# A change to a kernel

A Trainium2 kernel in Tile for eight cores. Each change is traced through the code before it is run; then its result is given, and at the end why.

## The inputs

From the reference program:

~~~python
kernel_name = 'mk_xattn_ffn_d1_seqx_r8_828e6c'
~~~

The reference program's inputs, by name, type and shape, before any split over the cores:

~~~text
x: bfloat16 [64, 128, 128]
ctx_768: bfloat16 [64, 77, 96]
L0_xattn_q_w: bfloat16 [128, 128]
L0_xattn_q_b: bfloat16 [128]
L0_xattn_kv_w: bfloat16 [96, 256]
L0_xattn_kv_b: bfloat16 [256]
L0_xattn_proj_w: bfloat16 [128, 128]
L0_xattn_proj_b: bfloat16 [128]
L0_ffn_gamma: bfloat16 [128]
L0_ffn_beta: bfloat16 [128]
L0_ffn_router_w: bfloat16 [8, 128]
L0_ffn_W1: bfloat16 [8, 128, 512]
L0_ffn_W2: bfloat16 [8, 512, 128]
~~~

## The kernel

This version passes the check below.

~~~python
import numpy as np
from concourse import mybir, bass
import concourse.tile as tile
SH = ("core_a", "core_b", "hbm")
def input_shard_spec():
    return {"x": (SH, None, None), "ctx_768": (SH, None, None)}
def kernel(tc, ins, outs):
    nc = tc.nc
    bf = mybir.dt.bfloat16
    f32 = mybir.dt.float32
    AF = mybir.ActivationFunctionType
    OP = mybir.AluOpType
    AX = mybir.AxisListType
    x, ctx = ins["x"], ins["ctx_768"]
    out = outs[0]
    B, N, D, M, C, H, E, F = 8, 128, 128, 77, 96, 16, 8, 512
    scale = 8.0 ** -0.5
    p = np.arange(128)
    mk = np.zeros((128, 4 + 4 * M), np.float32)
    for j in range(4):
        mk[:, j] = ((p // 8) % 4 == j)
        mk[:, 4 + j * M:4 + (j + 1) * M] = ((p % 32) == j)[:, None]
    mk_d = nc.inline_tensor(mk)
    from contextlib import ExitStack
    with ExitStack() as st:
        cp = st.enter_context(tc.sbuf_pool(name="cp", bufs=1))
        wk = st.enter_context(tc.sbuf_pool(name="wk", bufs=2))
        ps = st.enter_context(tc.psum_pool(name="ps", bufs=1))
        def pA(name):
            return ps.tile([128, 2, 512], f32, name=name, tag="A", bufs=3)
        def pS(name, tag, dt=f32):
            return ps.tile([128, 512 if dt == f32 else 1024], dt, name=name, tag=tag, bufs=1)
        xs = cp.tile([128, B, D], bf, name="xs")
        cs = cp.tile([M, B, C], bf, name="cs")
        qw = cp.tile([D, D], bf, name="qw")
        kvw = cp.tile([C + 1, 2 * D], bf, name="kvw")
        cols = cp.tile([128, 3], bf, name="cols")
        mkt = cp.tile([128, 4 + 4 * M], bf, name="mkt")
        pb = cp.tile([128, D], bf, name="pb")
        pw = cp.tile([D, D], bf, name="pw")
        rw = cp.tile([E, D], bf, name="rw")
        w1 = cp.tile([D, E, F], bf, name="w1")
        w2 = cp.tile([128, E, 4, D], bf, name="w2")
        xr = x[:, :, :].rearrange("b n d -> n b d")
        cr = ctx[:, :, :].rearrange("b m c -> m b c")
        w1r = ins["L0_ffn_W1"][:, :, :].rearrange("e d f -> d e f")
        w2r = ins["L0_ffn_W2"][:, :, :].rearrange("e (c f) d -> f e c d", f=128)
        nc.sync.dma_start(out=xs[:, 0:2], in_=xr[:, 0:2])
        nc.scalar.dma_start(out=cs[:, 0:4], in_=cr[:, 0:4])
        nc.sync.dma_start(out=kvw[0:C], in_=ins["L0_xattn_kv_w"][:, :])
        nc.scalar.dma_start(out=kvw[C:C + 1], in_=ins["L0_xattn_kv_b"][:].unsqueeze(0))
        nc.sync.dma_start(out=qw[:], in_=ins["L0_xattn_q_w"][:, :])
        nc.scalar.dma_start(out=cols[:, 0:1], in_=ins["L0_xattn_q_b"][:].unsqueeze(1))
        nc.gpsimd.dma_start(out=mkt[:], in_=mk_d[:, :])
        nc.sync.dma_start(out=xs[:, 2:8], in_=xr[:, 2:8])
        nc.sync.dma_start(out=cs[:, 4:8], in_=cr[:, 4:8])
        nc.sync.dma_start(out=cols[:, 1:2], in_=ins["L0_ffn_gamma"][:].unsqueeze(1))
        nc.sync.dma_start(out=cols[:, 2:3], in_=ins["L0_ffn_beta"][:].unsqueeze(1))
        nc.sync.dma_start(out=pb[:], in_=ins["L0_xattn_proj_b"][:].unsqueeze(0).to_broadcast([128, D]))
        nc.sync.dma_start(out=pw[:], in_=ins["L0_xattn_proj_w"][:, :])
        nc.sync.dma_start(out=rw[:], in_=ins["L0_ffn_router_w"][:, :])
        for e0 in range(0, E, 4):
            nc.sync.dma_start(out=w1[:, e0:e0 + 4], in_=w1r[:, e0:e0 + 4])
            for e in range(e0, e0 + 4):
                nc.sync.dma_start(out=w2[:, e], in_=w2r[:, e])
        idf = cp.tile([128, 128], f32, name="idf")
        nc.gpsimd.memset(idf[:], 0.0)
        nc.gpsimd.affine_select(out=idf[:], in_=idf[:], compare_op=OP.not_equal, fill=1.0, base=0,
                                pattern=[[-1, 128]], channel_multiplier=1)
        idb = cp.tile([128, 128], bf, name="idb")
        nc.gpsimd.tensor_copy(idb[:], idf[:])
        nh = cp.tile([128, 4], f32, name="nh")
        nc.gpsimd.memset(nh[:], -0.5)
        dummy = cp.tile([128, 1], f32, name="dummy")
        nc.scalar.activation(dummy[:], nh[:, 0:1], AF.Exp)
        ctxT = cp.tile([C + 1, B * M], bf, name="ctxT")
        nc.gpsimd.memset(ctxT[C:C + 1, :], 1.0)
        qbs = cp.tile([128, 1], f32, name="qbs")
        nc.gpsimd.tensor_scalar(qbs[:], cols[:, 0:1], scale, None, op0=OP.mult)
        mkf = cp.tile([128, 4], f32, name="mkf")
        nc.gpsimd.tensor_copy(mkf[:], mkt[:, 0:4])
        v9 = cp.tile([M, B, H, 9], bf, name="v9")
        nc.gpsimd.memset(v9[:, :, :, 8:9], 1.0)
        mx = cp.tile([128, 2, 4, 32], bf, name="mx")
        nc.gpsimd.memset(mx[:], 0.0)
        ebase = cp.tile([128, 4 * E], f32, name="ebase")
        nc.gpsimd.memset(ebase[:], float(np.exp(1.0 / 1.5)))
        st1 = cp.tile([128, B, 6], f32, name="st1")
        mv1 = cp.tile([128, B, 2], f32, name="mv1")
        r1 = cp.tile([128, B], f32, name="r1")
        xn = cp.tile([128, B, D], bf, name="xn")
        xnT = cp.tile([D, B * N], bf, name="xnT")
        qT = cp.tile([128, B * N], bf, name="qT")
        kT = cp.tile([128, B, M], bf, name="kT")
        kb = cp.tile([128, B, 4, M], bf, name="kb")
        def stage_ln(g):
            pr = slice(2 * g, 2 * g + 2)
            for b in (2 * g, 2 * g + 1):
                nc.vector.bn_stats(st1[:, b], xs[:, b])
                nc.vector.bn_aggr(mv1[:, b], st1[:, b])
            nc.vector.tensor_scalar(r1[:, pr], mv1[:, pr, 1], 1e-5, None, op0=OP.add)
            nc.gpsimd.tensor_tensor(r1[:, pr], r1[:, pr], nh[:, 0:2], op=OP.pow)
            for b in (2 * g, 2 * g + 1):
                nc.vector.tensor_scalar(xn[:, b], xs[:, b], mv1[:, b, 0:1], r1[:, b:b + 1], op0=OP.subtract, op1=OP.mult)
        def stage_q(g, tag):
            tp = pS("tp", tag, bf)
            for i in range(2):
                nc.tensor.transpose(tp[:, i * 128:(i + 1) * 128], xn[:, 2 * g + i], idb[:])
            cols_ = slice(g * 256, (g + 1) * 256)
            nc.scalar.copy(xnT[:, cols_], tp[:, 0:256])
            qp = pS("qp", tag)
            nc.tensor.matmul(qp[:, 0:256], lhsT=qw[:], rhs=xnT[:, cols_], start=True, stop=True)
            nc.scalar.activation(qT[:, cols_], qp[:, 0:256], AF.Identity, bias=qbs[:, 0:1], scale=scale)
        def stage_kv(g, tags, eng):
            ctp = pS("ctp", tags[0], bf)
            for b in range(4):
                nc.tensor.transpose(ctp[0:C, b * 78:b * 78 + M], cs[:, 4 * g + b], idb[0:M, 0:M])
            nc.vector.tensor_copy(ctxT[0:C, g * 4 * M:(g + 1) * 4 * M].rearrange("c (b m) -> c b m", m=M),
                                  ctp[0:C, 0:312].rearrange("c (b m) -> c b m", m=78)[:, :, 0:M])
            kp = pS("kp", tags[1])
            nc.tensor.matmul(kp[:, 0:4 * M], lhsT=kvw[:, 0:D], rhs=ctxT[:, g * 4 * M:(g + 1) * 4 * M], start=True, stop=True)
            nc.vector.tensor_copy(kT[:, 4 * g:4 * g + 4], kp[:, 0:4 * M].rearrange("p (b m) -> p b m", m=M))
            for j in range(4):
                eng.tensor_scalar(kb[:, 4 * g:4 * g + 4, j], kT[:, 4 * g:4 * g + 4], mkf[:, j:j + 1], None, op0=OP.mult)
            vp = pS("vp", tags[0])
            for b in range(4):
                nc.tensor.matmul(vp[0:M, b * 128:(b + 1) * 128], lhsT=ctxT[:, (4 * g + b) * M:(4 * g + b + 1) * M],
                                 rhs=kvw[:, D:2 * D], start=True, stop=True)
            nc.scalar.copy(v9[:, 4 * g:4 * g + 4, :, 0:8], vp[0:M, :].rearrange("m (b h d) -> m b h d", h=H, d=8))
        xb = cp.tile([128, B, D], f32, name="xb")
        x1 = cp.tile([128, B, D], f32, name="x1")
        st2 = cp.tile([128, B, 6], f32, name="st2")
        mv2 = cp.tile([128, B, 2], f32, name="mv2")
        ra = cp.tile([128, B, 4], f32, name="ra")
        zs = cp.tile([128, B, D], f32, name="zs")
        res = cp.tile([128, B, D], f32, name="res")
        nbf = cp.tile([D, B * N], bf, name="nbf")
        lg = cp.tile([128, B, E], f32, name="lg")
        S_of, nm_of, P_of, O_of, on_of, ot_of, nf_of = {}, {}, {}, {}, {}, {}, {}
        def s_mm(b, u):
            S = pA("S")
            S_of[b, u] = S
            for gg in range(2):
                g = 2 * u + gg
                nc.tensor.matmul(S[:, gg, 0:4 * M], lhsT=qT[32 * g:32 * g + 32, b * 128:(b + 1) * 128],
                                 rhs=kb[32 * g:32 * g + 32, b].rearrange("p j m -> p (j m)"), start=True, stop=True)
            nc.vector.tensor_reduce(mx[:, b % 2, 2 * u:2 * u + 2, 0:4], S[:, :, 0:4 * M].rearrange("p g (j m) -> p g j m", m=M),
                                    op=OP.max, axis=AX.X, negate=True)
        def nm_t(b):
            S = S_of[b, 1]
            nc.tensor.matmul(S[:, 1, 320:448], lhsT=mx[:, b % 2].rearrange("p g j -> p (g j)"), rhs=idb[:], start=True, stop=True)
            nm = wk.tile([128, 128], bf, name="nm")
            nc.scalar.copy(nm[:], S[:, 1, 320:448])
            nm_of[b] = nm
        def t_mm(b, u):
            T = pA("T")
            bs = slice(b * 128, (b + 1) * 128)
            nm = nm_of[b]
            for j in range(4):
                for gg in range(2):
                    g = 2 * u + gg
                    nc.tensor.matmul(T[0:M, gg, j * 128:(j + 1) * 128], lhsT=kb[32 * g:32 * g + 32, b, j],
                                     rhs=qT[32 * g:32 * g + 32, bs], start=True, stop=False)
                for gg in range(2):
                    g = 2 * u + gg
                    nc.tensor.matmul(T[0:M, gg, j * 128:(j + 1) * 128], lhsT=mkt[32 * g:32 * g + 32, 4 + j * M:4 + (j + 1) * M],
                                     rhs=nm[32 * g:32 * g + 32, :], start=False, stop=True)
            P = wk.tile([M, 2, 512], bf, name="P", bufs=3)
            nc.scalar.activation(P[:], T[0:M], AF.Exp)
            P_of[b, u] = P
        def pv(b, u):
            if u == 0:
                O_of[b] = pS("O", "O")
            O, P = O_of[b], P_of[b, u]
            for gg in range(2):
                for j in range(4):
                    h = (2 * u + gg) * 4 + j
                    nc.tensor.matmul(O[:, h * 9:(h + 1) * 9], lhsT=P[:, gg, j * 128:(j + 1) * 128], rhs=v9[:, b, h],
                                     start=True, stop=True)
        def norm(b):
            Ov = O_of[b][:, 0:144].rearrange("p (h d) -> p h d", d=9)
            rec = wk.tile([128, H, 1], f32, name="rec")
            nc.vector.reciprocal(rec[:], Ov[:, :, 8:9])
            on = wk.tile([128, H, 8], bf, name="on")
            nc.vector.tensor_tensor(on[:], Ov[:, :, 0:8], rec[:].to_broadcast([128, H, 8]), op=OP.mult)
            on_of[b] = on
        def o_t(b):
            otp = pS("otp", "M", bf)
            nc.tensor.transpose(otp[:, 0:128], on_of[b][:].rearrange("p h d -> p (h d)"), idb[:])
            ot = wk.tile([128, 128], bf, name="ot")
            nc.scalar.copy(ot[:], otp[:, 0:128])
            ot_of[b] = ot
        def proj(b):
            pp = pS("pp", "M")
            nc.tensor.matmul(pp[:, 0:128], lhsT=ot_of[b][:], rhs=pw[:], start=True, stop=True)
            nc.vector.tensor_tensor(x1[:, b], pp[:, 0:128], xb[:, b], op=OP.add)
            nc.vector.bn_stats(st2[:, b], x1[:, b])
            nc.vector.bn_aggr(mv2[:, b], st2[:, b])
            nc.gpsimd.tensor_scalar(ra[:, b, 0:1], mv2[:, b, 1:2], 1e-5, None, op0=OP.add)
            nc.gpsimd.tensor_scalar(ra[:, b, 1:2], mv2[:, b, 1:2], 1.0 + 1e-5, 1e-10, op0=OP.mult, op1=OP.add)
            nc.gpsimd.tensor_tensor(ra[:, b, 2:4], ra[:, b, 0:2], nh[:, 0:2], op=OP.pow)
        def zscale(b):
            nc.vector.tensor_scalar(zs[:, b], x1[:, b], mv2[:, b, 0:1], ra[:, b, 3:4], op0=OP.subtract, op1=OP.mult)
            z = wk.tile([128, D], f32, name="z")
            nc.gpsimd.tensor_scalar(z[:], x1[:, b], mv2[:, b, 0:1], ra[:, b, 2:3], op0=OP.subtract, op1=OP.mult)
            nc.gpsimd.tensor_tensor(res[:, b], z[:], x1[:, b], op=OP.add)
        def z_t(b):
            ztp = pS("ztp", "M")
            nc.tensor.transpose(ztp[:, 0:128], zs[:, b], idf[:])
            nc.scalar.activation(nbf[:, b * 128:(b + 1) * 128], ztp[:, 0:128], AF.Identity, scale=gam, bias=bet)
            nf = wk.tile([128, 128], f32, name="nf")
            nc.vector.tensor_scalar(nf[:], ztp[:, 0:128], gam, bet, op0=OP.mult, op1=OP.add)
            nf_of[b] = nf
        m8 = cp.tile([128, B, 8], f32, name="m8")
        def logit(b):
            lp = pS("lp", "M")
            nc.tensor.matmul(lp[:, 0:E], lhsT=nf_of[b][:], rhs=rwT[:], start=True, stop=True)
            nc.vector.tensor_copy(lg[:, b], lp[:, 0:E])
            nc.vector.max(m8[:, b], lg[:, b])
        le = cp.tile([128, B, E], f32, name="le")
        sm = cp.tile([128, B, 1], f32, name="sm")
        sel = cp.tile([128, B, E], f32, name="sel")
        wd = cp.tile([128, B, E], f32, name="wd")
        def router(g):
            q = slice(4 * g, 4 * g + 4)
            nc.gpsimd.tensor_tensor(le[:, q], lg[:, q], m8[:, q, 0:1].to_broadcast([128, 4, E]), op=OP.subtract)
            nc.gpsimd.tensor_tensor(le[:, q], ebase[:].rearrange("p (b e) -> p b e", e=E), le[:, q], op=OP.pow)
            nc.vector.tensor_tensor(sel[:, q], lg[:, q], m8[:, q, 1:2].to_broadcast([128, 4, E]), op=OP.is_ge)
            nc.vector.tensor_reduce(sm[:, q], le[:, q], op=OP.add, axis=AX.X)
            nc.vector.reciprocal(sm[:, q], sm[:, q])
            nc.vector.tensor_tensor(sel[:, q], sel[:, q], sm[:, q].to_broadcast([128, 4, E]), op=OP.mult)
            nc.vector.tensor_tensor(wd[:, q], le[:, q], sel[:, q], op=OP.mult)
        every = cp.tile([128, 2, 8, 512], bf, name="every")
        yb = cp.tile([128, 2, 512], bf, name="yb")
        hs_of = {}
        def mm1(g, e):
            hs = wk.tile([128, 4, 512], bf, name="hs", bufs=3)
            for c2 in range(2):
                hp = pA("hp")
                for c in range(2):
                    nc.tensor.matmul(hp[:, c], lhsT=w1[:, e, (2 * c2 + c) * 128:(2 * c2 + c + 1) * 128],
                                     rhs=nbf[:, g * 512:(g + 1) * 512], start=True, stop=True)
                nc.scalar.activation(hs[:, 2 * c2:2 * c2 + 2], hp[:], AF.Silu)
            hs_of[g, e] = hs
        def mm2(g, e):
            hs = hs_of[g, e]
            yp = pS("yp", "MO"[e % 2])
            for t in range(4):
                for c in range(4):
                    nc.tensor.matmul(yp[:, t * 128:(t + 1) * 128], lhsT=hs[:, c, t * 128:(t + 1) * 128], rhs=w2[:, e, c],
                                     start=(c == 0), stop=(c == 3))
            for t in range(4):
                b = 4 * g + t
                o = res[:, b] if e < E - 1 else yb[:, g, t * 128:(t + 1) * 128]
                nc.vector.scalar_tensor_tensor(o, yp[:, t * 128:(t + 1) * 128], wd[:, b, e:e + 1], res[:, b], op0=OP.mult, op1=OP.add)
        def finish(g):
            with tc.collective(replica_groups=[list(range(8))], shared_outs=[every[:, g]], sems=1) as cc:
                inc = cc.remote_dma_broadcast_einops(every[:, g], yb[:, g], remote_sem=cc.sems[0], repeat="R p f -> S p R f")
                cc.wait_inc(cc.sems[0], inc, acquire=[every[:, g]])
            ov = out[:, :, :].rearrange("(r b) n d -> b n r d", r=8)
            for t in range(4):
                eng = nc.sync if t % 2 == 0 else nc.scalar
                eng.dma_start(out=ov[4 * g + t], in_=every[:, g, :, t * 128:(t + 1) * 128])
        stage_ln(0)
        stage_kv(0, "OM", nc.vector)
        stage_q(0, "O")
        s_mm(0, 0)
        s_mm(0, 1)
        stage_ln(1)
        nm_t(0)
        s_mm(1, 0)
        colf = cp.tile([128, 3], f32, name="colf")
        nc.gpsimd.tensor_copy(colf[:], cols[:])
        gam, bet = colf[:, 1:2], colf[:, 2:3]
        nc.gpsimd.tensor_tensor(xb[:], xs[:], pb[:].unsqueeze(1).to_broadcast([128, B, D]), op=OP.add)
        rwf = cp.tile([E, D], f32, name="rwf")
        rwT = cp.tile([D, E], f32, name="rwT")
        for b in range(B + 1):
            if b < B:
                t_mm(b, 0)
            if b + 1 < B:
                s_mm(b + 1, 1)
            if b > 0:
                pv(b - 1, 1)
                norm(b - 1)
            if b > 1:
                zscale(b - 2)
            if b == 0:
                stage_q(1, "M")
            if b == 1:
                stage_q(2, "M")
            if b == 3:
                stage_q(3, "M")
            if b < B:
                t_mm(b, 1)
            if b + 1 < B:
                nm_t(b + 1)
            if b > 1:
                z_t(b - 2)
            if b + 2 < B:
                s_mm(b + 2, 0)
            if b > 0:
                o_t(b - 1)
            if b < B:
                pv(b, 0)
            if b > 1:
                logit(b - 2)
            if b > 0:
                proj(b - 1)
            if b == 0:
                stage_ln(2)
                nc.gpsimd.tensor_copy(rwf[:], rw[:])
                rp = pS("rp", "M")
                nc.tensor.transpose(rp[:, 0:E], rwf[:], idf[0:E, 0:E])
                nc.vector.tensor_copy(rwT[:], rp[:, 0:E])
            if b == 1:
                stage_kv(1, "MM", nc.gpsimd)
                stage_ln(3)
            if b == 5:
                router(0)
        zscale(B - 1)
        mm1(0, 0)
        z_t(B - 1)
        mm1(0, 1)
        logit(B - 1)
        router(1)
        seq = [(g, e) for g in range(2) for e in range(E)]
        for k in range(2, len(seq) + 2):
            if k < len(seq):
                mm1(*seq[k])
            mm2(*seq[k - 2])
            if seq[k - 2][1] == E - 1:
                finish(seq[k - 2][0])
~~~

## The check

Each version is built for the chip and then run in the instruction-level simulator with its race detector on. The run must end, and the outputs must be finite and agree with the reference within bounds. A version can fail by a data race, a semaphore race, a deadlock, NaN or inf, wrong values, a read of memory that it has not written, or a refusal by the build. The simulator fills memory that was never written with NaN and refuses most reads of bytes that still belong to an earlier tile. Tile gives a tile its slot at its first write; tiles of one tag take their slots in the order in which the code first writes them, while other ready work may be reordered; a deadlock over slots is found when the kernel is built.

## Change 1, to the kernel above

~~~diff
--- before.py
+++ after.py
@@ -1,4 +1,5 @@
 import numpy as np
+import ml_dtypes
 from concourse import mybir, bass
 import concourse.tile as tile
 SH = ("core_a", "core_b", "hbm")
@@ -16,16 +17,22 @@
     B, N, D, M, C, H, E, F = 8, 128, 128, 77, 96, 16, 8, 512
     scale = 8.0 ** -0.5
     p = np.arange(128)
-    mk = np.zeros((128, 4 + 4 * M), np.float32)
+    mk = np.zeros((128, 4 * M + 128), np.float32)
+    mf = np.zeros((128, 4 + 128), np.float32)
     for j in range(4):
-        mk[:, j] = ((p // 8) % 4 == j)
-        mk[:, 4 + j * M:4 + (j + 1) * M] = ((p % 32) == j)[:, None]
-    mk_d = nc.inline_tensor(mk)
+        mk[:, j * M:(j + 1) * M] = ((p % 32) == j)[:, None]
+        mf[:, j] = ((p // 8) % 4 == j)
+    mk[:, 4 * M:] = np.eye(128)
+    mf[:, 4:] = np.eye(128)
+    mk_d = nc.inline_tensor(mk.astype(ml_dtypes.bfloat16))
+    mf_d = nc.inline_tensor(mf)
     from contextlib import ExitStack
     with ExitStack() as st:
         cp = st.enter_context(tc.sbuf_pool(name="cp", bufs=1))
         wk = st.enter_context(tc.sbuf_pool(name="wk", bufs=2))
         ps = st.enter_context(tc.psum_pool(name="ps", bufs=1))
+        ET = mybir.EngineType
+        st.enter_context(tc.manual_schedule(engines={ET.PE, ET.Activation, ET.DVE, ET.Pool, ET.SP}))
         def pA(name):
             return ps.tile([128, 2, 512], f32, name=name, tag="A", bufs=3)
         def pS(name, tag, dt=f32):
@@ -35,7 +42,8 @@
         qw = cp.tile([D, D], bf, name="qw")
         kvw = cp.tile([C + 1, 2 * D], bf, name="kvw")
         cols = cp.tile([128, 3], bf, name="cols")
-        mkt = cp.tile([128, 4 + 4 * M], bf, name="mkt")
+        mkt = cp.tile([128, 4 * M + 128], bf, name="mkt")
+        mft = cp.tile([128, 4 + 128], f32, name="mft")
         pb = cp.tile([128, D], bf, name="pb")
         pw = cp.tile([D, D], bf, name="pw")
         rw = cp.tile([E, D], bf, name="rw")
@@ -47,44 +55,39 @@
         w2r = ins["L0_ffn_W2"][:, :, :].rearrange("e (c f) d -> f e c d", f=128)
         nc.sync.dma_start(out=xs[:, 0:2], in_=xr[:, 0:2])
         nc.scalar.dma_start(out=cs[:, 0:4], in_=cr[:, 0:4])
-        nc.sync.dma_start(out=kvw[0:C], in_=ins["L0_xattn_kv_w"][:, :])
+        nc.sync.dma_start(out=mkt[:], in_=mk_d[:, :])
+        nc.scalar.dma_start(out=kvw[0:C], in_=ins["L0_xattn_kv_w"][:, :])
+        nc.sync.dma_start(out=qw[:], in_=ins["L0_xattn_q_w"][:, :])
         nc.scalar.dma_start(out=kvw[C:C + 1], in_=ins["L0_xattn_kv_b"][:].unsqueeze(0))
-        nc.sync.dma_start(out=qw[:], in_=ins["L0_xattn_q_w"][:, :])
-        nc.scalar.dma_start(out=cols[:, 0:1], in_=ins["L0_xattn_q_b"][:].unsqueeze(1))
-        nc.gpsimd.dma_start(out=mkt[:], in_=mk_d[:, :])
         nc.sync.dma_start(out=xs[:, 2:8], in_=xr[:, 2:8])
+        nc.scalar.dma_start(out=mft[:], in_=mf_d[:, :])
+        nc.sync.dma_start(out=cols[:, 0:1], in_=ins["L0_xattn_q_b"][:].unsqueeze(1))
         nc.sync.dma_start(out=cs[:, 4:8], in_=cr[:, 4:8])
+        nc.sync.dma_start(out=pw[:], in_=ins["L0_xattn_proj_w"][:, :])
+        nc.sync.dma_start(out=pb[:], in_=ins["L0_xattn_proj_b"][:].unsqueeze(0).to_broadcast([128, D]))
         nc.sync.dma_start(out=cols[:, 1:2], in_=ins["L0_ffn_gamma"][:].unsqueeze(1))
         nc.sync.dma_start(out=cols[:, 2:3], in_=ins["L0_ffn_beta"][:].unsqueeze(1))
-        nc.sync.dma_start(out=pb[:], in_=ins["L0_xattn_proj_b"][:].unsqueeze(0).to_broadcast([128, D]))
-        nc.sync.dma_start(out=pw[:], in_=ins["L0_xattn_proj_w"][:, :])
         nc.sync.dma_start(out=rw[:], in_=ins["L0_ffn_router_w"][:, :])
         for e0 in range(0, E, 4):
             nc.sync.dma_start(out=w1[:, e0:e0 + 4], in_=w1r[:, e0:e0 + 4])
             for e in range(e0, e0 + 4):
                 nc.sync.dma_start(out=w2[:, e], in_=w2r[:, e])
-        idf = cp.tile([128, 128], f32, name="idf")
-        nc.gpsimd.memset(idf[:], 0.0)
-        nc.gpsimd.affine_select(out=idf[:], in_=idf[:], compare_op=OP.not_equal, fill=1.0, base=0,
-                                pattern=[[-1, 128]], channel_multiplier=1)
-        idb = cp.tile([128, 128], bf, name="idb")
-        nc.gpsimd.tensor_copy(idb[:], idf[:])
+        idb = mkt[:, 4 * M:4 * M + 128]
+        idf = mft[:, 4:132]
         nh = cp.tile([128, 4], f32, name="nh")
         nc.gpsimd.memset(nh[:], -0.5)
         dummy = cp.tile([128, 1], f32, name="dummy")
         nc.scalar.activation(dummy[:], nh[:, 0:1], AF.Exp)
+        mx = cp.tile([128, 3, 4, 32], bf, name="mx")
         ctxT = cp.tile([C + 1, B * M], bf, name="ctxT")
-        nc.gpsimd.memset(ctxT[C:C + 1, :], 1.0)
+        v9 = cp.tile([M, B, H, 9], bf, name="v9")
+        ebase = cp.tile([128, 4 * E], f32, name="ebase")
         qbs = cp.tile([128, 1], f32, name="qbs")
-        nc.gpsimd.tensor_scalar(qbs[:], cols[:, 0:1], scale, None, op0=OP.mult)
-        mkf = cp.tile([128, 4], f32, name="mkf")
-        nc.gpsimd.tensor_copy(mkf[:], mkt[:, 0:4])
-        v9 = cp.tile([M, B, H, 9], bf, name="v9")
-        nc.gpsimd.memset(v9[:, :, :, 8:9], 1.0)
-        mx = cp.tile([128, 2, 4, 32], bf, name="mx")
-        nc.gpsimd.memset(mx[:], 0.0)
-        ebase = cp.tile([128, 4 * E], f32, name="ebase")
-        nc.gpsimd.memset(ebase[:], float(np.exp(1.0 / 1.5)))
+        colf = cp.tile([128, 2], f32, name="colf")
+        gam, bet = colf[:, 0:1], colf[:, 1:2]
+        rwf = cp.tile([E, D], f32, name="rwf")
+        rwT = cp.tile([D, E], f32, name="rwT")
+        xb = cp.tile([128, B, D], f32, name="xb")
         st1 = cp.tile([128, B, 6], f32, name="st1")
         mv1 = cp.tile([128, B, 2], f32, name="mv1")
         r1 = cp.tile([128, B], f32, name="r1")
@@ -93,45 +96,50 @@
         qT = cp.tile([128, B * N], bf, name="qT")
         kT = cp.tile([128, B, M], bf, name="kT")
         kb = cp.tile([128, B, 4, M], bf, name="kb")
-        def stage_ln(g):
+        def ln_stats(g):
             pr = slice(2 * g, 2 * g + 2)
             for b in (2 * g, 2 * g + 1):
                 nc.vector.bn_stats(st1[:, b], xs[:, b])
                 nc.vector.bn_aggr(mv1[:, b], st1[:, b])
             nc.vector.tensor_scalar(r1[:, pr], mv1[:, pr, 1], 1e-5, None, op0=OP.add)
             nc.gpsimd.tensor_tensor(r1[:, pr], r1[:, pr], nh[:, 0:2], op=OP.pow)
+        def ln_apply(g):
             for b in (2 * g, 2 * g + 1):
                 nc.vector.tensor_scalar(xn[:, b], xs[:, b], mv1[:, b, 0:1], r1[:, b:b + 1], op0=OP.subtract, op1=OP.mult)
-        def stage_q(g, tag):
+        def q_t(g, tag):
             tp = pS("tp", tag, bf)
             for i in range(2):
-                nc.tensor.transpose(tp[:, i * 128:(i + 1) * 128], xn[:, 2 * g + i], idb[:])
+                nc.tensor.transpose(tp[:, i * 128:(i + 1) * 128], xn[:, 2 * g + i], idb)
+            nc.scalar.copy(xnT[:, g * 256:(g + 1) * 256], tp[:, 0:256])
+        def q_mm(g, tag):
             cols_ = slice(g * 256, (g + 1) * 256)
-            nc.scalar.copy(xnT[:, cols_], tp[:, 0:256])
             qp = pS("qp", tag)
             nc.tensor.matmul(qp[:, 0:256], lhsT=qw[:], rhs=xnT[:, cols_], start=True, stop=True)
             nc.scalar.activation(qT[:, cols_], qp[:, 0:256], AF.Identity, bias=qbs[:, 0:1], scale=scale)
-        def stage_kv(g, tags, eng):
-            ctp = pS("ctp", tags[0], bf)
-            for b in range(4):
-                nc.tensor.transpose(ctp[0:C, b * 78:b * 78 + M], cs[:, 4 * g + b], idb[0:M, 0:M])
-            nc.vector.tensor_copy(ctxT[0:C, g * 4 * M:(g + 1) * 4 * M].rearrange("c (b m) -> c b m", m=M),
-                                  ctp[0:C, 0:312].rearrange("c (b m) -> c b m", m=78)[:, :, 0:M])
-            kp = pS("kp", tags[1])
-            nc.tensor.matmul(kp[:, 0:4 * M], lhsT=kvw[:, 0:D], rhs=ctxT[:, g * 4 * M:(g + 1) * 4 * M], start=True, stop=True)
-            nc.vector.tensor_copy(kT[:, 4 * g:4 * g + 4], kp[:, 0:4 * M].rearrange("p (b m) -> p b m", m=M))
+        def c_t(g, tag):
+            ctp = pS("ctp", tag, bf)
+            for i in range(2):
+                nc.tensor.transpose(ctp[0:C, i * 78:i * 78 + M], cs[:, 2 * g + i], idb[0:M, 0:M])
+            nc.vector.tensor_copy(ctxT[0:C, g * 2 * M:(g + 1) * 2 * M].rearrange("c (b m) -> c b m", m=M),
+                                  ctp[0:C, 0:156].rearrange("c (b m) -> c b m", m=78)[:, :, 0:M])
+        def k_mm(g, tag):
+            kp = pS("kp", tag)
+            nc.tensor.matmul(kp[:, 0:2 * M], lhsT=kvw[:, 0:D], rhs=ctxT[:, g * 2 * M:(g + 1) * 2 * M], start=True, stop=True)
+            kv_ = kT[:, 2 * g:2 * g + 2]
+            nc.vector.tensor_copy(kv_, kp[:, 0:2 * M].rearrange("p (b m) -> p b m", m=M))
             for j in range(4):
-                eng.tensor_scalar(kb[:, 4 * g:4 * g + 4, j], kT[:, 4 * g:4 * g + 4], mkf[:, j:j + 1], None, op0=OP.mult)
-            vp = pS("vp", tags[0])
-            for b in range(4):
-                nc.tensor.matmul(vp[0:M, b * 128:(b + 1) * 128], lhsT=ctxT[:, (4 * g + b) * M:(4 * g + b + 1) * M],
+                nc.vector.tensor_scalar(kb[:, 2 * g:2 * g + 2, j], kv_, mft[:, j:j + 1], None, op0=OP.mult)
+        def v_mm(g, tag):
+            vp = pS("vp", tag)
+            for i in range(2):
+                nc.tensor.matmul(vp[0:M, i * 128:(i + 1) * 128], lhsT=ctxT[:, (2 * g + i) * M:(2 * g + i + 1) * M],
                                  rhs=kvw[:, D:2 * D], start=True, stop=True)
-            nc.scalar.copy(v9[:, 4 * g:4 * g + 4, :, 0:8], vp[0:M, :].rearrange("m (b h d) -> m b h d", h=H, d=8))
-        xb = cp.tile([128, B, D], f32, name="xb")
+            nc.scalar.copy(v9[:, 2 * g:2 * g + 2, :, 0:8], vp[0:M, 0:256].rearrange("m (b h d) -> m b h d", h=H, d=8))
         x1 = cp.tile([128, B, D], f32, name="x1")
         st2 = cp.tile([128, B, 6], f32, name="st2")
         mv2 = cp.tile([128, B, 2], f32, name="mv2")
-        ra = cp.tile([128, B, 4], f32, name="ra")
+        va = cp.tile([128, 4, 2, 2], f32, name="va")
+        ra = cp.tile([128, 4, 2, 2], f32, name="ra")
         zs = cp.tile([128, B, D], f32, name="zs")
         res = cp.tile([128, B, D], f32, name="res")
         nbf = cp.tile([D, B * N], bf, name="nbf")
@@ -144,11 +152,13 @@
                 g = 2 * u + gg
                 nc.tensor.matmul(S[:, gg, 0:4 * M], lhsT=qT[32 * g:32 * g + 32, b * 128:(b + 1) * 128],
                                  rhs=kb[32 * g:32 * g + 32, b].rearrange("p j m -> p (j m)"), start=True, stop=True)
-            nc.vector.tensor_reduce(mx[:, b % 2, 2 * u:2 * u + 2, 0:4], S[:, :, 0:4 * M].rearrange("p g (j m) -> p g j m", m=M),
+        def s_max(b, u):
+            S = S_of[b, u]
+            nc.vector.tensor_reduce(mx[:, b % 3, 2 * u:2 * u + 2, 0:4], S[:, :, 0:4 * M].rearrange("p g (j m) -> p g j m", m=M),
                                     op=OP.max, axis=AX.X, negate=True)
         def nm_t(b):
             S = S_of[b, 1]
-            nc.tensor.matmul(S[:, 1, 320:448], lhsT=mx[:, b % 2].rearrange("p g j -> p (g j)"), rhs=idb[:], start=True, stop=True)
+            nc.tensor.matmul(S[:, 1, 320:448], lhsT=mx[:, b % 3].rearrange("p g j -> p (g j)"), rhs=idb, start=True, stop=True)
             nm = wk.tile([128, 128], bf, name="nm")
             nc.scalar.copy(nm[:], S[:, 1, 320:448])
             nm_of[b] = nm
@@ -163,68 +173,85 @@
                                      rhs=qT[32 * g:32 * g + 32, bs], start=True, stop=False)
                 for gg in range(2):
                     g = 2 * u + gg
-                    nc.tensor.matmul(T[0:M, gg, j * 128:(j + 1) * 128], lhsT=mkt[32 * g:32 * g + 32, 4 + j * M:4 + (j + 1) * M],
+                    nc.tensor.matmul(T[0:M, gg, j * 128:(j + 1) * 128], lhsT=mkt[32 * g:32 * g + 32, j * M:(j + 1) * M],
                                      rhs=nm[32 * g:32 * g + 32, :], start=False, stop=True)
             P = wk.tile([M, 2, 512], bf, name="P", bufs=3)
             nc.scalar.activation(P[:], T[0:M], AF.Exp)
             P_of[b, u] = P
         def pv(b, u):
-            if u == 0:
-                O_of[b] = pS("O", "O")
-            O, P = O_of[b], P_of[b, u]
+            if b % 2 == 0 and u == 0:
+                O_of[b // 2] = pS("O", "O")
+            O, P = O_of[b // 2], P_of[b, u]
             for gg in range(2):
                 for j in range(4):
                     h = (2 * u + gg) * 4 + j
-                    nc.tensor.matmul(O[:, h * 9:(h + 1) * 9], lhsT=P[:, gg, j * 128:(j + 1) * 128], rhs=v9[:, b, h],
+                    c0 = (b % 2) * 144 + h * 9
+                    nc.tensor.matmul(O[:, c0:c0 + 9], lhsT=P[:, gg, j * 128:(j + 1) * 128], rhs=v9[:, b, h],
                                      start=True, stop=True)
-        def norm(b):
-            Ov = O_of[b][:, 0:144].rearrange("p (h d) -> p h d", d=9)
-            rec = wk.tile([128, H, 1], f32, name="rec")
+            for i in range(0):
+                nc.tensor.matmul(O[:, 288:512], lhsT=idb, rhs=xs[:].rearrange("p b d -> p (b d)")[:, 0:224], start=True, stop=True)
+        def norm(p):
+            Ov = O_of[p][:, 0:288].rearrange("p (h d) -> p h d", d=9)
+            rec = wk.tile([128, 2 * H, 1], f32, name="rec")
             nc.vector.reciprocal(rec[:], Ov[:, :, 8:9])
-            on = wk.tile([128, H, 8], bf, name="on")
-            nc.vector.tensor_tensor(on[:], Ov[:, :, 0:8], rec[:].to_broadcast([128, H, 8]), op=OP.mult)
-            on_of[b] = on
-        def o_t(b):
+            on = wk.tile([128, 2 * H, 8], bf, name="on")
+            nc.vector.tensor_tensor(on[:], Ov[:, :, 0:8], rec[:].to_broadcast([128, 2 * H, 8]), op=OP.mult)
+            on_of[p] = on
+        def o_t(p):
             otp = pS("otp", "M", bf)
-            nc.tensor.transpose(otp[:, 0:128], on_of[b][:].rearrange("p h d -> p (h d)"), idb[:])
-            ot = wk.tile([128, 128], bf, name="ot")
-            nc.scalar.copy(ot[:], otp[:, 0:128])
-            ot_of[b] = ot
-        def proj(b):
+            on = on_of[p][:].rearrange("p h d -> p (h d)")
+            for i in range(2):
+                nc.tensor.transpose(otp[:, i * 128:(i + 1) * 128], on[:, i * 128:(i + 1) * 128], idb)
+            ot = wk.tile([128, 256], bf, name="ot")
+            nc.scalar.copy(ot[:], otp[:, 0:256])
+            ot_of[p] = ot
+        def proj(p):
+            pr = slice(2 * p, 2 * p + 2)
             pp = pS("pp", "M")
-            nc.tensor.matmul(pp[:, 0:128], lhsT=ot_of[b][:], rhs=pw[:], start=True, stop=True)
-            nc.vector.tensor_tensor(x1[:, b], pp[:, 0:128], xb[:, b], op=OP.add)
-            nc.vector.bn_stats(st2[:, b], x1[:, b])
-            nc.vector.bn_aggr(mv2[:, b], st2[:, b])
-            nc.gpsimd.tensor_scalar(ra[:, b, 0:1], mv2[:, b, 1:2], 1e-5, None, op0=OP.add)
-            nc.gpsimd.tensor_scalar(ra[:, b, 1:2], mv2[:, b, 1:2], 1.0 + 1e-5, 1e-10, op0=OP.mult, op1=OP.add)
-            nc.gpsimd.tensor_tensor(ra[:, b, 2:4], ra[:, b, 0:2], nh[:, 0:2], op=OP.pow)
-        def zscale(b):
-            nc.vector.tensor_scalar(zs[:, b], x1[:, b], mv2[:, b, 0:1], ra[:, b, 3:4], op0=OP.subtract, op1=OP.mult)
-            z = wk.tile([128, D], f32, name="z")
-            nc.gpsimd.tensor_scalar(z[:], x1[:, b], mv2[:, b, 0:1], ra[:, b, 2:3], op0=OP.subtract, op1=OP.mult)
-            nc.gpsimd.tensor_tensor(res[:, b], z[:], x1[:, b], op=OP.add)
-        def z_t(b):
+            for i in range(2):
+                nc.tensor.matmul(pp[:, i * 128:(i + 1) * 128], lhsT=ot_of[p][:, i * 128:(i + 1) * 128], rhs=pw[:], start=True, stop=True)
+            nc.vector.tensor_tensor(x1[:, pr], pp[:, 0:256].rearrange("p (b d) -> p b d", d=D), xb[:, pr], op=OP.add)
+            for b in (2 * p, 2 * p + 1):
+                nc.vector.bn_stats(st2[:, b], x1[:, b])
+                nc.vector.bn_aggr(mv2[:, b], st2[:, b])
+            nc.vector.tensor_scalar(va[:, p, :, 0], mv2[:, pr, 1], 1e-5, None, op0=OP.add)
+            nc.vector.tensor_scalar(va[:, p, :, 1], mv2[:, pr, 1], 1.0 + 1e-5, 1e-10, op0=OP.mult, op1=OP.add)
+            nc.gpsimd.tensor_tensor(ra[:, p].rearrange("p b k -> p (b k)"), va[:, p].rearrange("p b k -> p (b k)"), nh[:], op=OP.pow)
+            for i in range(2):
+                b = 2 * p + i
+                z = wk.tile([128, D], f32, name="z")
+                nc.gpsimd.tensor_scalar(z[:], x1[:, b], mv2[:, b, 0:1], ra[:, p, i, 0:1], op0=OP.subtract, op1=OP.mult)
+                nc.gpsimd.tensor_tensor(res[:, b], z[:], x1[:, b], op=OP.add)
+        def zscale(p):
+            for i in range(2):
+                b = 2 * p + i
+                nc.vector.tensor_scalar(zs[:, b], x1[:, b], mv2[:, b, 0:1], ra[:, p, i, 1:2], op0=OP.subtract, op1=OP.mult)
+        def z_t(p):
             ztp = pS("ztp", "M")
-            nc.tensor.transpose(ztp[:, 0:128], zs[:, b], idf[:])
-            nc.scalar.activation(nbf[:, b * 128:(b + 1) * 128], ztp[:, 0:128], AF.Identity, scale=gam, bias=bet)
-            nf = wk.tile([128, 128], f32, name="nf")
-            nc.vector.tensor_scalar(nf[:], ztp[:, 0:128], gam, bet, op0=OP.mult, op1=OP.add)
-            nf_of[b] = nf
+            for i in range(2):
+                nc.tensor.transpose(ztp[:, i * 128:(i + 1) * 128], zs[:, 2 * p + i], idf)
+            nf = wk.tile([128, 256], f32, name="nf")
+            nc.vector.tensor_scalar(nf[:], ztp[:, 0:256], gam, bet, op0=OP.mult, op1=OP.add)
+            nc.scalar.copy(nbf[:, p * 256:(p + 1) * 256], nf[:])
+            nf_of[p] = nf
         m8 = cp.tile([128, B, 8], f32, name="m8")
-        def logit(b):
+        def logit(p):
             lp = pS("lp", "M")
-            nc.tensor.matmul(lp[:, 0:E], lhsT=nf_of[b][:], rhs=rwT[:], start=True, stop=True)
-            nc.vector.tensor_copy(lg[:, b], lp[:, 0:E])
-            nc.vector.max(m8[:, b], lg[:, b])
+            for i in range(2):
+                nc.tensor.matmul(lp[:, i * E:(i + 1) * E], lhsT=nf_of[p][:, i * 128:(i + 1) * 128], rhs=rwT[:], start=True, stop=True)
+            nc.vector.tensor_copy(lg[:, 2 * p:2 * p + 2], lp[:, 0:2 * E].rearrange("p (b e) -> p b e", e=E))
+            for b in (2 * p, 2 * p + 1):
+                nc.vector.max(m8[:, b], lg[:, b])
         le = cp.tile([128, B, E], f32, name="le")
         sm = cp.tile([128, B, 1], f32, name="sm")
         sel = cp.tile([128, B, E], f32, name="sel")
         wd = cp.tile([128, B, E], f32, name="wd")
-        def router(g):
+        def router_a(g):
             q = slice(4 * g, 4 * g + 4)
             nc.gpsimd.tensor_tensor(le[:, q], lg[:, q], m8[:, q, 0:1].to_broadcast([128, 4, E]), op=OP.subtract)
             nc.gpsimd.tensor_tensor(le[:, q], ebase[:].rearrange("p (b e) -> p b e", e=E), le[:, q], op=OP.pow)
+        def router_b(g):
+            q = slice(4 * g, 4 * g + 4)
             nc.vector.tensor_tensor(sel[:, q], lg[:, q], m8[:, q, 1:2].to_broadcast([128, 4, E]), op=OP.is_ge)
             nc.vector.tensor_reduce(sm[:, q], le[:, q], op=OP.add, axis=AX.X)
             nc.vector.reciprocal(sm[:, q], sm[:, q])
@@ -244,7 +271,7 @@
             hs_of[g, e] = hs
         def mm2(g, e):
             hs = hs_of[g, e]
-            yp = pS("yp", "MO"[e % 2])
+            yp = pS("yp", "OM"[e % 2])
             for t in range(4):
                 for c in range(4):
                     nc.tensor.matmul(yp[:, t * 128:(t + 1) * 128], lhsT=hs[:, c, t * 128:(t + 1) * 128], rhs=w2[:, e, c],
@@ -261,73 +288,108 @@
             for t in range(4):
                 eng = nc.sync if t % 2 == 0 else nc.scalar
                 eng.dma_start(out=ov[4 * g + t], in_=every[:, g, :, t * 128:(t + 1) * 128])
-        stage_ln(0)
-        stage_kv(0, "OM", nc.vector)
-        stage_q(0, "O")
+        ln_stats(0)
+        nc.gpsimd.memset(ctxT[C:C + 1, :], 1.0)
+        c_t(0, "O")
+        ln_apply(0)
+        q_t(0, "M")
+        k_mm(0, "O")
+        nc.gpsimd.tensor_scalar(qbs[:], cols[:, 0:1], scale, None, op0=OP.mult)
+        q_mm(0, "M")
+        nc.gpsimd.memset(mx[:], 0.0)
+        nc.gpsimd.memset(v9[:, :, :, 8:9], 1.0)
         s_mm(0, 0)
         s_mm(0, 1)
-        stage_ln(1)
+        v_mm(0, "O")
+        s_max(0, 0)
+        s_mm(1, 0)
+        s_max(0, 1)
         nm_t(0)
-        s_mm(1, 0)
-        colf = cp.tile([128, 3], f32, name="colf")
-        nc.gpsimd.tensor_copy(colf[:], cols[:])
-        gam, bet = colf[:, 1:2], colf[:, 2:3]
-        nc.gpsimd.tensor_tensor(xb[:], xs[:], pb[:].unsqueeze(1).to_broadcast([128, B, D]), op=OP.add)
-        rwf = cp.tile([E, D], f32, name="rwf")
-        rwT = cp.tile([D, E], f32, name="rwT")
+        ln_stats(1)
+        s_max(1, 0)
+        s_mm(1, 1)
+        c_t(1, "O")
+        ln_apply(1)
+        nc.gpsimd.tensor_copy(colf[:], cols[:, 1:3])
+        nc.gpsimd.tensor_copy(rwf[:], rw[:])
         for b in range(B + 1):
+            if b + 1 < B:
+                if b == 0:
+                    s_max(1, 1)
+                nm_t(b + 1)
             if b < B:
                 t_mm(b, 0)
-            if b + 1 < B:
-                s_mm(b + 1, 1)
-            if b > 0:
-                pv(b - 1, 1)
-                norm(b - 1)
-            if b > 1:
-                zscale(b - 2)
             if b == 0:
-                stage_q(1, "M")
-            if b == 1:
-                stage_q(2, "M")
-            if b == 3:
-                stage_q(3, "M")
-            if b < B:
-                t_mm(b, 1)
-            if b + 1 < B:
-                nm_t(b + 1)
-            if b > 1:
-                z_t(b - 2)
+                k_mm(1, "O")
+                q_t(1, "M")
+                q_mm(1, "M")
+                v_mm(1, "O")
             if b + 2 < B:
                 s_mm(b + 2, 0)
             if b > 0:
-                o_t(b - 1)
+                pv(b - 1, 1)
+            if b + 2 < B:
+                s_max(b + 2, 0)
+            if b > 0 and b % 2 == 0:
+                norm(b // 2 - 1)
+            if b >= 4 and b % 2 == 0:
+                zscale(b // 2 - 2)
+                z_t(b // 2 - 2)
+            if b >= 3 and b % 2 == 1:
+                proj((b - 3) // 2)
+            if b == 0:
+                nc.gpsimd.tensor_tensor(xb[:], xs[:], pb[:].unsqueeze(1).to_broadcast([128, B, D]), op=OP.add)
+                nc.gpsimd.memset(ebase[:], float(np.exp(1.0 / 1.5)))
+            if b in (0, 2):
+                ln_stats(b // 2 + 2)
+            if b < B:
+                t_mm(b, 1)
+            if b + 2 < B:
+                s_mm(b + 2, 1)
             if b < B:
                 pv(b, 0)
-            if b > 1:
-                logit(b - 2)
-            if b > 0:
-                proj(b - 1)
-            if b == 0:
-                stage_ln(2)
-                nc.gpsimd.tensor_copy(rwf[:], rw[:])
+            if b + 2 < B:
+                s_max(b + 2, 1)
+            if b in (0, 2):
+                c_t(b // 2 + 2, "M")
+                ln_apply(b // 2 + 2)
+            if b == 2:
+                o_t(0)
+            if b >= 4 and b % 2 == 0:
+                o_t(b // 2 - 1)
+            if b in (1, 3):
+                g = (b + 3) // 2
+                k_mm(g, "M")
+                q_t(g, "M")
+                q_mm(g, "M")
+                v_mm(g, "M")
+            if b == 2:
                 rp = pS("rp", "M")
                 nc.tensor.transpose(rp[:, 0:E], rwf[:], idf[0:E, 0:E])
                 nc.vector.tensor_copy(rwT[:], rp[:, 0:E])
-            if b == 1:
-                stage_kv(1, "MM", nc.gpsimd)
-                stage_ln(3)
-            if b == 5:
-                router(0)
-        zscale(B - 1)
+            if b >= 5 and b % 2 == 1:
+                logit((b - 5) // 2)
+            if b == 7:
+                router_a(0)
         mm1(0, 0)
-        z_t(B - 1)
         mm1(0, 1)
-        logit(B - 1)
-        router(1)
+        proj(3)
+        router_b(0)
+        logit(2)
+        mm2(0, 0)
+        mm1(0, 2)
+        zscale(3)
+        z_t(3)
+        mm2(0, 1)
+        mm1(0, 3)
+        logit(3)
+        router_a(1)
+        router_b(1)
+        mm2(0, 2)
         seq = [(g, e) for g in range(2) for e in range(E)]
-        for k in range(2, len(seq) + 2):
+        for k in range(4, len(seq) + 1):
             if k < len(seq):
                 mm1(*seq[k])
-            mm2(*seq[k - 2])
-            if seq[k - 2][1] == E - 1:
-                finish(seq[k - 2][0])
+            mm2(*seq[k - 1])
+            if seq[k - 1][1] == E - 1:
+                finish(seq[k - 1][0])
~~~

### Trace

1. The diff in its order.
   - Constants: `mk` becomes bf16 [128, 436] (four masks, then an identity), and `mf` is f32 [128, 132] (head mask, then an identity). `idb` and `idf` become views of `mkt` and `mft`.
   - `tc.manual_schedule` is entered for five engines.
   - DMA starts are reordered between SP and ACT.
   - `mx` grows to three slots, `colf` shrinks to two columns, and `va` and `ra` become [128, 4, 2, 2].
   - The LN, q, k and v stages are split and work on pairs of batches.
   - `s_max` leaves `s_mm`. `pv`, `norm`, `o_t`, `proj`, `zscale`, `z_t` and `logit` work on pairs, and `router` is halved.
   - The `yp` tag becomes `"OM"[e % 2]`, and the driver loop and tail are rewritten.

2. Constants. `mk[:, j*M:(j+1)*M]` fills columns 0..307 and the identity fills 308..435. `idb = mkt[:, 4*M:4*M+128]` matches that, and `t_mm` now reads `mkt[..., j*M:(j+1)*M]`. `mf[:, 0:4]` feeds `mft[:, j:j+1]`, and `idf = mft[:, 4:132]` is the f32 identity. Does a DMA cast now fall on HWDGE? The Trainium skill's DMA page ties casting to GpSimd. `mk` is converted with `astype(ml_dtypes.bfloat16)` before its sync DMA, and `mf` is f32 into f32, so neither casts. The dropped gpsimd DMA was the casting one.

3. PSUM space. Tag A is three tiles of two banks, and O and M are one bank each, so eight banks as before. The new widths are 288 f32 in O, 256 f32 for `pp` and `ztp`, and 256 bf16 for `otp`. Each fits a 2 KiB bank.

4. Fixed order makes slot cycles the main question. Tag A before the loop: S00, S01, S10 fill slots 0, 1, 2. S11 takes S00's slot, and `s_max(0, 0)` is already written. At b=0, T00 takes S01's slot, freed by the copy in `nm_t(0)`. S20 takes S10's, freed by `s_max(1, 0)`. T01 takes S11's, freed by `nm_t(1)`, which follows `s_max(1, 1)` at the head of the trip. S21 takes T00's, freed by its Exp.
   - Middle trip b: T(b,0) takes S(b+1,0), reduced in trip b-1. S(b+2,0) takes T(b-1,1), already under Exp. T(b,1) takes S(b+1,1), copied by `nm_t(b+1)`. S(b+2,1) takes T(b,0).
   - At b=7 no S is made, and `hp` follows the last T tiles. Every releaser is written earlier, so tag A has no cycle.

5. Tag O: `ctp0`, `kp0`, `vp0`, `ctp1`, `kp1`, `vp1`, then `O_of[0]` at `pv(0, 0)`. Can `O_of[1]` be written before `norm(0)`? At b=2 the order is `pv(1, 1)`, `norm(0)`, then `pv(2, 0)`. The same holds at b=4 and b=6. `norm(3)` runs at b=8, before `mm2(0, 0)` asks for O.

6. Tag M: q(0); q(1); `ctp2` at b=0; `kp2`, q(2), `vp2` at b=1; `ctp3`, `otp0`, `rp` at b=2; `pp0`, `kp3`, q(3), `vp3` at b=3; `ztp0`, `otp1` at b=4; `pp1`, `lp0` at b=5; then the same alternation to `ztp2`, `otp3` at b=8. In the tail: `pp3`, `lp2`, `ztp3`, `yp(0,1)`, `lp3`. `lp3` needs the DVE reads of `yp(0,1)`, which are written before it and need `wd` from `router_b(0)`, also earlier. Each tile's reader precedes the next tile's first writer in program order, so this tag closes as well.

7. SBUF rings. `P` has three buffers: P(1,1) reuses P(0,0), read by `pv(0, 0)` in trip 0. In general P(b,1) reuses P(b-1,0). `nm` has two: `nm_t(2)` at b=1 reuses `nm` 0, last read by `t_mm(0, 1)` at b=0. `hs` has three: `mm1(0, 3)` reuses `hs` 0 after `mm2(0, 0)`, and at k the reuse is of k-3, already consumed. `nf` has two: `z_t(3)` reuses pair 1's, read by `logit(1)` at b=7. None waits forwards.

8. Does a value get read before its producer in the new order? Batch 2 needs `qT` and `kb` at `s_mm(2, 0)` in trip 0; `k_mm(1)` and `q_mm(1)` stand just above. Batch 4 at b=2 uses stage 2 from b=1, and batch 6 at b=4 uses stage 3 from b=3. `v_mm(1)` at b=0 precedes `pv(2, 0)`. `ln_apply(2)` and `c_t(2)` at b=0 precede their uses at b=1. `xb` and `ebase` are written at b=0, `colf` and `rwf` before the loop, and `rwT` at b=2 before `logit(0)` at b=5.

9. `mx` is zeroed before `s_max(0, 0)`. Slot b%3 is rewritten by `s_max(3, 0)` at b=1, after `nm_t(0)` read it. The zero columns 4..31 are never overwritten, so `nm` rows match the masks. `nm_t` writes bank 1 of S(b,1) while DVE may be reducing S there; its operand `mx` comes from those very reductions, which orders the two engines, as the PSUM page requires for one bank.

10. Arithmetic. `c0 = (b % 2) * 144 + h * 9` spans 0..287, and `norm` views 32 groups of nine. `pv` uses single `start=True` matmuls, so clearing the bank's written-bits harms no sum. `for i in range(0)` emits nothing. `va[..., 0]` is var + 1e-5 and `va[..., 1]` is var·(1+1e-5) + 1e-10; one pow over four elements with `nh[:]` gives both powers. `z` uses index 0 and `zscale` index 1, matching the former `2:3` and `3:4`. `gam` and `bet` are columns 0 and 1 of a copy of `cols[:, 1:3]`.

11. Operand legality. A bf16 transpose writes slots in pairs per the PSUM page. In `c_t`, 77 elements start at columns 0 and 78, so each padding lands on column 77 or 155, which the `0:M` slice skips. Pool reads only SBUF: `va`, `ra`, `x1`, `mv2`, `lg`, `m8`. `nc.scalar.copy(nbf, nf)` casts f32 to bf16 within SBUF.

12. Tail counts. Explicit calls give `mm1` 0..3 and `mm2` 0..2. The loop k=4..16 gives `mm1` 4..15 and `mm2` 3..15, all once, with `finish` after entries 7 and 15. `mm1(0, 0)` needs `nbf` pairs 0 and 1, done by b=6; `mm1(1, 0)` at k=8 follows `z_t(3)`. `finish(0)` now puts output DMAs in ACT's fixed order before later Silu work. They wait on peers' broadcasts, which depend on group 0 work alone, so no circle forms across cores. `finish` keeps its lines and uses a distinct `every[:, g]` per group.

13. Weighing. No producer, slot or value fault emerged. The riskiest new access is `lp3` on tag M behind `yp(0,1)` under a fixed order; `router_b(0)`, written before `mm2(0, 0)`, closes it. What remains is how `manual_schedule` treats the collective. The forecast is that the version passes.

Verdict before the run: it passes the check (chance of passing: 83 in 100).

### Result

The version passed the check.

## Why change 1 passed

A near version read memory that it had not written, or went out of bounds:

~~~text
concourse.bass_interp.WorkerFailure: Worker process crashed during simulation: 1 (exit code 1), 2 (exit code 1), 3 (exit code 1), 4 (exit code 1), 5 (exit code 1), 6 (exit code 1), 7 (exit code 1), 8 (exit code 1)
Worker 1 raised RuntimeError: Attempt to read data for sbuf tensor lg_173 (id: 45) accessed memory that's partially uninitialized
(The other workers' errors are in this exception's `raised`, and on stderr.)
~~~

From that version to this one:

~~~diff
--- before.py
+++ after.py
@@ -376,4 +376,5 @@
         proj(3)
         router_b(0)
+        logit(2)
         mm2(0, 0)
         mm1(0, 2)
~~~

The move from `logit(b)` per batch to `logit(p)` per pair could most easily have left a gap in `lg`. Inside the loop, `if b >= 5 and b % 2 == 1:` fires only at b=5 and b=7, so `logit((b - 5) // 2)` covers pairs 0 and 1, batches 0 to 3. Those are what `router_a(0)` reads. Pairs 2 and 3 must come from the tail: `logit(2)` writes `lg[:, 4:6]` and `m8` for batches 4 and 5, and `logit(3)` does batches 6 and 7. `router_a(1)` then reads `lg[:, 4:8]`.

The near version lacks exactly that `logit(2)`. Its message says `lg_173` was read while "partially uninitialized". Half the slice, batches 6 and 7, had been written and half had not. The likely reader is the subtract in `router_a(1)`, the first in the code to read `lg` of batches 4 and 5; the message names the tensor, not the instruction. The rule is the check's own: a version can fail by a read of memory that it has not written.

The added call stands after `z_t(2)` at b=8, which fills `nf_of[2]`, and before `router_a(1)`. It uses tag M between `pp3` and `ztp3`, and the readers of `pp3` are already written, so the slot comes free. The kernel before the change was covered by `logit(b - 2)` for batches 0 to 6 and `logit(B - 1)`.

On a chip. No chip run of this version is shown, and a pass in the simulator leaves that open.

The trace in hindsight. Steps 6 and 8 bear most on the outcome. Step 6 lists `lp2` in the tail, but only as a slot on tag M. Step 8 asks about producers and checks `qT`, `kb`, `xb` and `rwT`, yet does not follow `lg` to its reader, so the place where the near version broke was not closed outright.

Step 12 is false in "which depend on group 0 work alone": at k=8 `mm1(1, 0)` is written before `mm2(0, 7)` and `finish(0)`, and it needs `nbf` of pairs 2 and 3 under the fixed PE order. No circle follows, since `z_t(3)` stands earlier.

Step 4 is incomplete at the end: `if b + 2 < B:` already makes no S at b=6, where T(6,1) takes the slot of T(5,1) and not of S(7,1). The Exp of T(5,1) is written earlier, so its finding of no cycle holds.

Step 13 left the treatment of the collective under `manual_schedule` open; the pass settles that for the check.

To carry over. When per-batch calls become per-pair calls split between a loop and a hand-written tail, list which pairs each part produces and match them to the slice the consumer reads, here `lg[:, 4:8]` in `router_a(1)`.
